# A change to a kernel

A Trainium2 kernel in raw Bass. Each change is traced through the code before it is run; then its result is given, and at the end why.

## The inputs

From the reference program:

~~~python
kernel_name = 'mk_adaln_d1_jaxref_r4_e0b12a'
_drawn_inputs = setup_inputs
def setup_inputs(seed: int=0):
    np.random.seed(seed)
    _w = jnp.asarray
    def _L0_attn_setup():
        import jax, jax.numpy as jnp
        import numpy as np
        key = jax.random.key(seed)
        k1, k2, k3 = jax.random.split(key, 3)
        N, S, D = (8, 512, 256)
        x = jax.random.normal(k1, (N, S, D), dtype=jnp.float32)
        std = np.sqrt(2.0 / D).astype(np.float32)
        w_lhs = jax.random.normal(k2, (1, 1, D), dtype=jnp.float32) * std
        w_rhs = jax.random.normal(k3, (1, 1, D), dtype=jnp.float32) * std
        return {'x': x, 'w_lhs': w_lhs, 'w_rhs': w_rhs}
    _L0_attn_in = _L0_attn_setup()
    def _L0_ffn_setup():
        import jax, jax.numpy as jnp
        import numpy as np
        HIDDEN = 256
        INTER = 1024
        key = jax.random.key(seed)
        k1, k2, k3, k4, k5 = jax.random.split(key, 5)
        hidden_states = jax.random.normal(k1, (4, 512, HIDDEN), dtype=jnp.float32)
        W1 = jax.random.normal(k2, (HIDDEN, INTER), dtype=jnp.float32) * (1.0 / np.sqrt(HIDDEN))
        b1 = jax.random.normal(k3, (INTER,), dtype=jnp.float32) * 0.02
        W2 = jax.random.normal(k4, (INTER, HIDDEN), dtype=jnp.float32) * (1.0 / np.sqrt(INTER))
        b2 = jax.random.normal(k5, (HIDDEN,), dtype=jnp.float32) * 0.02
        return {'hidden_states': hidden_states, 'W1': W1, 'b1': b1, 'W2': W2, 'b2': b2}
    _L0_ffn_in = _L0_ffn_setup()
    _L0_c = _w((lambda *s: np.random.randn(*s).astype(np.float32) * 0.05)(8, 256))
    _L0_wmod = _w((lambda *s: np.random.randn(*s).astype(np.float32) * 0.05)(256, 6 * 256) * 256 ** (-0.5))
    _d = {'L0_attn_x': _L0_attn_in['x'], 'L0_attn_w_lhs': _L0_attn_in['w_lhs'], 'L0_attn_w_rhs': _L0_attn_in['w_rhs'], 'L0_ffn_W1': _L0_ffn_in['W1'], 'L0_ffn_b1': _L0_ffn_in['b1'], 'L0_ffn_W2': _L0_ffn_in['W2'], 'L0_ffn_b2': _L0_ffn_in['b2'], 'L0_c': _L0_c, 'L0_wmod': _L0_wmod}
    _x0 = _d['L0_attn_x']
    _d['L0_attn_x'] = jax.random.normal(jax.random.fold_in(jax.random.key(seed), 1), (8, 1024, 256), dtype=_x0.dtype)
    del _x0
    return _d
def setup_inputs(seed=0):
    import zlib
    import numpy as np
    out = dict(_drawn_inputs(seed))
    spreads = {}
    factors = {'L0_attn_w_lhs': 8.0, 'L0_attn_w_rhs': 8.0, 'L0_ffn_b1': 8.0, 'L0_ffn_b2': 8.0}
    for name, (base, spread) in spreads.items():
        noise = np.random.default_rng([zlib.crc32(name.encode()), seed]).standard_normal(out[name].shape)
        drawn = base * np.exp(spread * noise) if base else spread * noise
        out[name] = jnp.asarray(drawn.astype(out[name].dtype))
    for name, factor in factors.items():
        out[name] = (out[name] * factor).astype(out[name].dtype)
    return out
~~~

## The kernel

This version passes the check below. Parts that the changes do not touch are left out, as marked.

~~~python
from contextlib import ExitStack
import concourse.bass as bass
from concourse import mybir
F32 = mybir.dt.float32
F32R = mybir.dt.float32r
ALU = mybir.AluOpType
ACT = mybir.ActivationFunctionType
AX = mybir.AxisListType
P = 128
EPS = 1e-5
BEFORE_STEPS = {
    "pe": """
        MA.0+ T0.0+ MF.1+ MF.0+ SA.0+ T0.1+
    """,
    "act": """
        MA.0+ T0.0+ T0.1+
    """,
    "dve": """
        L1.0+ SI.0+ N0.0+ L1.1+ T0.0+ N0.1+ T0.1+
    """,
    "pool": """
        L1.0+ N0.0+ L1.1+ N0.1+
    """,
    "sp": """
    """,
}
FIRST_STEPS = {
    "pe": """
        MF.2 MF.3 SC.0 SC.1 MD.0 SC.2 SC.3 SC.4 SC.5 MB.0 SC.6 SC.7 AU.0 AU.1 AV.0 WR.0 AV.1 MB.1 AV.2 AV.3 AV.4
        AV.5 AV.6 AV.7 TP.0
    """,
    "act": """
        WS.0 N1.0+ EU.0 EU.1 EU.2 EX.0 MC.0 EU.3 L1.0+ EX.1 EX.2 TH.0+ EX.3 N1.1+ EX.4 EX.5 RL.0+ EX.6 N2.0
        EX.7 TH.1+ RL.1+ T2.0
    """,
    "dve": """
        MF.0 WQ.0 SC.0 SC.1 L1.0+ SC.2 GA.0 SC.3 BH.0+ SC.4 SC.5 SU.0 SU.1 SC.6 SC.7 SU.2 SB.0 SB.1 SU.3 SB.2
        L1.1+ AV.0 SB.3 SB.4 AV.1 AV.2 BH.1+ SB.5 AV.3 TH.0+ SB.6 AV.4 SB.7 XG.0 AV.5 AV.6 TH.1+ AV.7 XG.1
        T2.0 VO.0
    """,
    "pool": """
        L1.0+ WS.0 XC.0 WQ.0 L1.1+ XC.1 XC.2 XC.3 L2.0 L2.1
    """,
    "sp": """
        GB.0 SH.0+ AM.0 XT.1+ RH.0+ SH.1+ RH.1+ X0.0+
    """,
}
SECOND_STEPS = {
    "pe": """
        SC.0 SC.1 F.0- SC.2 F.1- SC.3 F.2- SC.4 SC.5 G.0- F.3- F.4- SC.6 F.5- G.1- G.2- SC.7 F.6- G.3- F.7-
        G.4- G.5- G.6- G.7- F.8- F.9- F.10- G.8- F.11- AV.0 AV.1 F.12- F.13- G.9- AV.2 G.10- G.11- F.14- AV.3
        F.15- AV.4 AV.5 G.12- G.13- AV.6 AV.7 G.14- G.15-
    """,
    "act": """
        N2.1- VN.0 F.0- F.1- V.0 F.2- VN.1 F.3- T2.1- F.4- N1.0+ F.5- F.6- V.1 F.7- L1.0+ MP.0 F.8- F.9- EX.0
        SM.0 EX.1 SM.1 F.10- EX.2 F.11- N1.1+ EX.3 SM.2 TH.0+ F.12- MP.1 SM.3 F.13- EX.4 SM.4 EX.5 SM.5 TH.1+
        N2.0 EX.6 SM.6 EX.7 SM.7 F.14- F.15- MC.0 RL.0+ RL.1+ T2.0
    """,
    "dve": """
        SC.0 XG.2- B2.1- SC.1 XG.3- VL.0 SC.2 SC.3 ST.0 V.0 QT.0 SC.4 ST.1 VL.1 L1.0+ SC.5 ST.2 ST.3 T2.1-
        SC.6 SC.7 QT.1 MX.0 V.1 BH.0+ VP.0+ OUT.0- SB.0 SB.1 L1.1+ SB.2 SM.0 SM.1 SB.3 MX.1 MX.2 AV.0 AV.1
        SM.2 BH.1+ AV.2 XG.0 SB.4 SB.5 SM.3 TH.0+ SM.4 AV.3 SB.6 SM.5 AV.4 SB.7 B2.0 AV.5 SM.6 TH.1+ SM.7 AV.6
        AV.7 XG.1 OUT.1- T2.0
    """,
    "pool": """
        F.0- F.1- F.2- F.3- L1.0+ XC.0 F.4- XC.1 F.5- F.6- F.7- F.8- XC.2 F.9- L1.1+ F.10- F.11- L2.0 F.12-
        XC.3 F.13- F.14- F.15- L2.1
    """,
    "sp": """
        AM.0 GA.0- S2.1- X1.0 R2.1- XT.0+ QW.0 SW.0 QR.0 SR.0 SW.1 AS.0+ MW.0 SR.1 MR.0 XT.1+ QW.1 O0.0- GB.0
        SH.0+ QR.1 RH.0+ MW.1 MR.1 SH.1+ RH.1+ S2.0 R2.0 X0.0+ O1.0- O1.1-
    """,
}
STEPS = {
    "pe": """
        SC.0 SC.1 F.0- SC.2 SC.3 F.1- SC.4 F.2- F.3- G.0- SC.5 F.4- G.1- SC.6 SC.7 F.5- G.2- G.3- G.4- F.6-
        F.7- G.5- F.8- G.6- G.7- F.9- F.10- AV.0 F.11- G.8- F.12- AV.1 AV.2 G.9- AV.3 F.13- G.10- G.11- AV.4
        F.14- G.12- F.15- G.13- AV.5 AV.6 AV.7 G.14- G.15-
    """,
    "act": """
        N2.1- V.0 F.0- F.1- F.2- F.3- VN.1 F.4- T2.1- N1.0+ L1.0+ MC.0 V.1 F.5- F.6- F.7- MP.0 F.8- EX.0 EX.1
        SM.0 SM.1 F.9- F.10- EX.2 SM.2 EX.3 F.11- SM.3 TH.0+ MP.1 N1.1+ F.12- EX.4 SM.4 F.13- EX.5 SM.5 N2.0
        EX.6 TH.1+ SM.6 EX.7 RL.0+ SM.7 F.14- F.15- RL.1+ T2.0
    """,
    "dve": """
        B2.1- SC.0 XG.2- SC.1 XG.3- SC.2 ST.0 SC.3 QT.0 SC.4 ST.1 V.0 ST.2 L1.0+ ST.3 SC.5 VL.1 SC.6 SC.7 QT.1
        MX.0 T2.1- BH.0+ V.1 VP.0+ MX.1 SB.0 SB.1 OUT.0- SM.0 SB.2 SB.3 MX.2 SM.1 AV.0 L1.1+ SM.2 SM.3 AV.1
        AV.2 SB.4 BH.1+ AV.3 SB.5 SM.4 XG.0 SB.6 TH.0+ AV.4 SB.7 SM.5 B2.0 TH.1+ XG.1 SM.6 AV.5 SM.7 AV.6 AV.7
        OUT.1- T2.0
    """,
# ... lines 91 to 99 left out
LAST_STEPS = {
    "pe": """
        SC.0 SC.1 F.0- F.1- SC.2 SC.3 F.2- F.3- SC.4 SC.5 G.0- SC.6 SC.7 G.1- F.4- G.2- F.5- F.6- G.3- G.4-
        F.7- G.5- G.6- F.8- G.7- F.9- F.10- AV.0 G.8- F.11- AV.1 AV.2 G.9- F.12- F.13- AV.3 G.10- G.11- AV.4
        AV.5 F.14- G.12- F.15- G.13- AV.6 G.14- G.15- AV.7
    """,
    "act": """
# ... lines 107 to 110 left out
    "dve": """
        B2.1- SC.0 XG.2- XG.3- SC.1 ST.0 SC.2 ST.1 SC.3 QT.0 V.0 SC.4 SC.5 SC.6 ST.2 SC.7 QT.1 ST.3 VL.1 MX.0
        T2.1- V.1 MX.1 SB.0 SB.1 OUT.0- SM.0 SM.1 SB.2 SB.3 MX.2 AV.0 SM.2 AV.1 XG.0 AV.2 SB.4 SM.3 SB.5 AV.3
        SB.6 SM.4 SM.5 B2.0 AV.4 SB.7 AV.5 XG.1 SM.6 SM.7 AV.6 T2.0 OUT.1- AV.7
    """,
    "pool": """
# ... lines 117 to 124 left out
AFTER_STEPS = {
# ... lines 126 to 143 left out
    def __init__(self, orders, which, turn_base):
        suffixes = {"-": "prev", "+": "next"}
        self.steps = {}
        for engine, order in orders.items():
            self.steps[engine] = []
            for step in order.split():
                if suffixes.get(step[-1], "this") in which:
                    kind, number = step.rstrip("+-").split(".")
                    self.steps[engine].append((kind, int(number)))
        self.has = which
        self.turn_base = turn_base
        self.turns = [step for step in self.steps["dve"] if step[0] in ("TH", "T2")]
    def turn(self, b, kind, n):
        return self.turn_base(b) + self.turns.index((kind, n))
def phases(NB):
    made = {}
    def add(name, which, turn_base, steps):
        made[name] = Phase(steps, which, turn_base)
        return len(made[name].turns)
# ... lines 163 to 170 left out
def block_kernel(nc, x, w_lhs, w_rhs, W1, b1, W2, b2, cT, wmod, out):
    NB, ROWS, D = x.shape
    FF = W1.shape[1]
    T = ROWS // P
    DK = D // P
    FT = FF // P
    HR = ROWS // 2
    HT = T // 2
    QP = 32
    Q = P // QP
    RING = 3
    VW = D + 2
    VP = D + 4
    assert T == 8 and DK == 2 and FT == 8 and HR == 512 and NB >= 4
    NF = 2 * FT
    first_col = [P * j for j in range(T)]
    first_col[3], first_col[7] = 2 * P, 6 * P
    QCOLS = [(0, 1, 2), (1, 2, 3), (2, 3), (0, 3)]
    UPPER, TURNS = 26, 6
    PACKED = [0, 3, 6, 8]
    MAX_ORDER = [3, 0, 1, 2]
    PH = phases(NB)
    x_rows = x.rearrange("b (h t p) d -> b h p t d", p=P, h=2)
    out_rows = out.rearrange("b (h t p) d -> b h p t d", p=P, h=2)
    mod_rows = nc.dram_tensor("mod_rows", [NB, 4, D], F32, kind="Internal").ap()
    score_blocks = nc.dram_tensor("score_blocks", [2, P, Q * 2 * P], F32, kind="Internal").ap()
    quarter_blocks = nc.dram_tensor("quarter_blocks", [2, P, Q * TURNS * QP], F32, kind="Internal").ap()
    max_rows = nc.dram_tensor("max_rows", [2, P, HT], F32, kind="Internal").ap()
    block_rows = nc.dram_tensor("block_rows", [P, D * HT], F32, kind="Internal").ap()
    with ExitStack() as ctx:
        sb = lambda name, shape, dt=F32: ctx.enter_context(nc.sbuf_tensor(name, shape, dt))
        psum = lambda name, shape: ctx.enter_context(nc.psum_tensor(name, shape, F32))
        sem = lambda name: ctx.enter_context(nc.semaphore(name))
# ... lines 204 to 211 left out
        S = sb("S", [P, T, ROWS])
# ... lines 213 to 219 left out
        with nc.sbuf_tensor("W1_sb", [P, DK, FF], F32) as W1_sb, nc.sbuf_tensor("W2_sb", [P, FT, D], F32) as W2_sb:
            pass
        with nc.sbuf_tensor("stage", [P, 2, Q, HT, 2, QP], F32) as stage, \
                nc.sbuf_tensor("stage_lr", [P, T, P], F32) as stage_lr, nc.sbuf_tensor("soft", [P, RING, T, P], F32) as soft:
            stage_q = [q.rearrange("p a b -> p (a b)")[:, 0:Q * TURNS * QP] for q in (soft[:, RING - 1], stage_lr[:])]
        Phi, Plo = sb("Phi", [P, RING, T, P], F32R), sb("Plo", [P, RING, T, P], F32R)
        with nc.sbuf_tensor("L_first", [P, DK, ROWS], F32) as L_first, nc.sbuf_tensor("R_first", [P, DK, ROWS], F32) as R_first:
            pass
        Lhi, Llo = sb("Lhi", [P, DK, ROWS], F32R), sb("Llo", [P, DK, ROWS], F32R)
        Rhi, Rlo = sb("Rhi", [P, DK, ROWS], F32R), sb("Rlo", [P, DK, ROWS], F32R)
        with nc.sbuf_tensor("V_unsplit", [P, T, 2 * VP], F32) as V_unsplit:
            V_first = V_unsplit[:, :, VP:VP + VW]
        V = sb("V", [P, T, 2 * VP], F32R)
        sb("behind_V", [P, 96])
        x_cur = sb("x_cur", [P, T, D])
        x_mlp = sb("x_mlp", [P, T, D])
        ln_v, ln_t = sb("ln_v", [P, HT, D]), sb("ln_t", [P, HT, D])
        blocks = sb("blocks", [P, DK * Q * HT * QP])
        by_chunk = blocks[:].rearrange("p (q k t r) -> p k t q r", q=Q, t=HT, r=QP)
        by_feature = blocks[:].rearrange("p (i k t r) -> p k t i r", i=Q, t=HT, r=QP)
        featT = sb("featT", [P, DK, HR])
        hid = sb("hid", [P, 2, HR])
        hid_hi, hid_lo = sb("hid_hi", [P, RING, HR], F32R), sb("hid_lo", [P, RING, HR], F32R)
        h2hi, h2lo = sb("h2hi", [P, DK, ROWS], F32R), sb("h2lo", [P, DK, ROWS], F32R)
        stats, stats1 = sb("stats", [P, HT, 6]), sb("stats1", [P, HT, 6])
        mv1, nm1, rs1 = sb("mv1", [P, T, 2]), sb("nm1", [P, T]), sb("rs1", [P, T])
        mv2, nm2, rs2 = sb("mv2", [P, T, 2]), sb("nm2", [P, T]), sb("rs2", [P, T])
        var_eps, half_power = sb("var_eps", [P, HT]), sb("half_power", [P, HT])
        row_max, part_max = sb("row_max", [P, T]), sb("part_max", [P, 2, 4, HT])
        inv_sum = sb("inv_sum", [P, 1])
        nb1, nb2 = sb("nb1", [P, T]), sb("nb2", [P, T])
        mod_l, mod_r = sb("mod_l", [P, 2 * DK]), sb("mod_r", [P, 2 * DK])
        w_sign, w_abs, w_root = sb("w_sign", [P, 2, DK]), sb("w_abs", [P, 2, DK]), sb("w_root", [P, 2, DK])
        root_power, root, root_r, sign_r = sb("root_power", [P, 2, DK]), sb("root", [P, DK]), sb("root_r", [P, DK]), sb("sign_r", [P, DK])
        wmod_a = S[:, 7, :].rearrange("p (k n) -> p k n", k=DK)
        wmod_b = x_mlp[:].rearrange("p (k m) d -> p k (m d)", k=DK)
        cT_sb = hid[:, 0, 0:DK * NB].rearrange("p (k b) -> p k b", b=NB)
        siluT = hid[:, 0, 64:64 + DK * NB].rearrange("p (k b) -> p k b", b=NB)
        sig = hid[:, 1, 0:DK * NB].rearrange("p (k b) -> p k b", b=NB)
        sig1 = hid[:, 1, 64:64 + DK * NB].rearrange("p (k b) -> p k b", b=NB)
        sig2 = hid[:, 1, 128:128 + DK * NB].rearrange("p (k b) -> p k b", b=NB)
        signs = hid[:, 1, 256:256 + 2 * DK * NB].rearrange("p (m k b) -> p m k b", m=2, k=DK)
        mags = hid[:, 1, 320:320 + 2 * DK * NB].rearrange("p (m k b) -> p m k b", m=2, k=DK)
        row_cols = hid[:, 0, 256:256 + NB * 4 * DK]
        by_batch = hid[0:NB * 4 * DK, 0, 384:384 + P]
        score = [psum("score0", [P, ROWS]), psum("score1", [P, ROWS])]
        col = [psum("col0", [P, HR]), psum("col1", [P, HR])]
        acc = psum("acc", [P, 2, 2, D])
        mod_a_ps = score[1][:, 0:2 * DK * NB]
        mod_b_ps = acc[:, 0, 0, 0:4 * DK * NB]
        by_batch_ps = acc[0:NB * 4 * DK, 1, 0, 0:P]
        max_ps = score[1]
        max_in = [stage[:, 0].rearrange("p u v t r -> p (u v t r)")[:, 0:HR], s_flat[:, at:at + HR]]
        featT_ps = [[col[0][:], col[1][:]], [score[1][:, 0:HR], score[1][:, HR:ROWS]]]
        first_max = [col[0], col[1]]
        first_turn = [score[1][:, 0:HR], score[1][:, HR:ROWS]]
        last_acc = [score[t // 2][:, t % 2 * HR:t % 2 * HR + D] for t in range(HT)]
        av_ps = [score[0][:, 0:VW], score[0][:, HR:HR + VW]]
        c_in, scale_in, bias_in = sem("c_in"), sem("scale_in"), sem("bias_in")
        wmod_a_in, wmod_b_in, w_in = sem("wmod_a_in"), sem("wmod_b_in"), sem("w_in")
        mods_stored = sem("mods_stored")
        ln1_in = sem("ln1_in")
        x_in = [sem("x_in0"), sem("x_in1")]
        scale_mod_in, shift_mod_in, gb_b2_in, gb_in = sem("scale_mod_in"), sem("shift_mod_in"), sem("gb_b2_in"), sem("gb_in")
        stored = [sem("stored0"), sem("stored1")]
        passed = sem("passed")
        const_ready, pool_const = sem("const_ready"), sem("pool_const")
        silu_step, sig_step = sem("silu_step"), sem("sig_step")
        modT_mm, mod_mm, mod_step = sem("modT_mm"), sem("mod_mm"), sem("mod_step")
        row_cols_ready = sem("row_cols_ready")
        modT_ready, mods_ready = sem("modT_ready"), sem("mods_ready")
        w_hi_ready, w_ready = sem("w_hi_ready"), sem("w_ready")
        scores_done, scores_read = sem("scores_done"), sem("scores_read")
        parts_done = sem("parts_done")
        max_done, left_done, max_ready = sem("max_done"), sem("left_done"), sem("max_ready")
        max_stored, max_loaded = sem("max_stored"), sem("max_loaded")
        stage_done, stage_stored, scores_turned = sem("stage_done"), [sem("stage_stored0"), sem("stage_stored1")], [sem("scores_turned0"), sem("scores_turned1")]
        quarter_done, quarter_stored, quarter_turned = [[sem(f"quarter_{what}{h}") for h in range(2)] for what in ("done", "stored", "turned")]
        sub_done, exp_done, phi_done, plo_done = sem("sub_done"), sem("exp_done"), sem("phi_done"), sem("plo_done")
        sub_upper, exp_upper = sem("sub_upper"), sem("exp_upper")
        v_first = [sem("v_first0"), sem("v_first1")]
        featT_done, l_ready, r_ready = sem("featT_done"), sem("l_ready"), sem("r_ready")
        blocks_done, blocks_stored, turned, feat_mod = sem("blocks_done"), sem("blocks_stored"), sem("turned"), sem("feat_mod")
        mod_l_ready, mod_r_ready = sem("mod_l_ready"), sem("mod_r_ready")
        av_done, av_read, inv_ready = sem("av_done"), sem("av_read"), sem("inv_ready")
        av_scaled, x2_stats, x2_mv = sem("av_scaled"), sem("x2_stats"), sem("x2_mv")
        xc_done, xg_done = sem("xc_done"), sem("xg_done")
        ln1_stats, ln1_mv, ln1_eps, ln1_rstd, ln1_done = sem("ln1_stats"), sem("ln1_mv"), sem("ln1_eps"), sem("ln1_rstd"), sem("ln1_done")
        ln1_power, ln2_power = sem("ln1_power"), sem("ln2_power")
        ln2_eps, ln2_rstd, ln2_done = sem("ln2_eps"), sem("ln2_rstd"), sem("ln2_done")
        v_mean, v_ln, v_hi, v_done = sem("v_mean"), sem("v_ln"), sem("v_hi"), sem("v_done")
        col_done, col_read = sem("col_done"), sem("col_read")
        mod_a_ready, mod_b_ready = sem("mod_a_ready"), sem("mod_b_ready")
        feat_hi, feat_done, right_lo = sem("feat_hi"), sem("feat_done"), sem("right_lo")
        w_step, w_abs_ready, w_power, roots_ready = sem("w_step"), sem("w_abs_ready"), sem("w_power"), sem("roots_ready")
        hid_hi_done, hid_lo_done = sem("hid_hi_done"), sem("hid_lo_done")
        acc_first_done, acc_done, acc_mul, out_done = sem("acc_first_done"), sem("acc_done"), sem("acc_mul"), sem("out_done")
        last_lo_done, tile_done, tile_mul, tile_out, last_out = sem("last_lo_done"), sem("tile_done"), sem("tile_mul"), sem("tile_out"), sem("last_out")
        def wait(eng, semaphore, value):
            if not (isinstance(value, int) and value <= 0):
                eng.wait_ge(semaphore, value)
        def wait_apart(eng, semaphore, value):
            eng.wait_ge(semaphore, value)
            eng.sem_inc(passed, 1)
        def over_batches(eng, part):
            part(-1, PH["before"])
            part(0, PH["first"])
            part(1, PH["second"])
            with eng.Fori(2, NB - 1) as b:
                part(b, PH["middle"])
            part(NB - 1, PH["last"])
            part(NB, PH["after"])
        block = ctx.enter_context(nc.Block())
        @block.sync
        def _(sp):
            sp.sem_inc(stored[1], 16)
            wmod_rows = wmod.rearrange("(k p) n -> p k n", p=P)
            sp.dma_start(x_cur[:, 0:HT, :], x_rows[0, 0]).then_inc(x_in[0], 16)
            sp.dma_start(cT_sb, cT.rearrange("(k p) b -> p k b", p=P)).then_inc(c_in, 16)
            sp.dma_start(wmod_a, wmod_rows[:, :, 0:2 * D]).then_inc(wmod_a_in, 16)
            sp.dma_start(wl[:], w_lhs).then_inc(scale_in, 16)
            sp.dma_start(wr[:], w_rhs).then_inc(scale_in, 16)
            sp.dma_start(x_cur[:, HT:T, :], x_rows[0, 1]).then_inc(x_in[1], 16)
            sp.dma_start(wmod_b, wmod_rows[:, :, 2 * D:6 * D]).then_inc(wmod_b_in, 16)
            sp.dma_start(b1T[:], b1).then_inc(bias_in, 16)
            sp.dma_start(b2T[:], b2).then_inc(bias_in, 16)
            sp.dma_start(W1_sb[:], W1.rearrange("(k p) n -> p k n", p=P)).then_inc(w_in, 16)
            sp.dma_start(W2_sb[:], W2.rearrange("(i p) d -> p i d", p=P)).then_inc(w_in, 16)
            sp.dma_start(ln_t[:], x_rows[1, 0]).then_inc(ln1_in, 16)
            sp.wait_ge(mods_ready, 1)
            sp.dma_start(mod_rows.rearrange("b a (k c) -> (b a k) c", c=P), by_batch).then_inc(mods_stored, 16)
            sp.wait_ge(mods_stored, 16)
            def store_blocks(turn):
                sp.wait_ge(blocks_done, turn + 1)
                sp.dma_start(block_rows, blocks[:]).then_inc(blocks_stored, 16)
            def load_turned(turn, without_dma):
                sp.wait_ge(blocks_stored, 16 * (turn - without_dma) + 16)
                for q in range(Q):
                    cols = slice(q * DK * P, (q + 1) * DK * P)
                    sp.dma_start(blocks[q * QP:(q + 1) * QP, :].rearrange("a (i f) -> a i f", i=Q),
                                 block_rows[:, cols].rearrange("(i a) f -> a i f", a=QP)).then_inc(turned, 16)
            def part(b, ph):
                f = b - 1
                for kind, n in ph.steps["sp"]:
                    if kind == "AM":
                        if ph in (PH["first"], PH["second"]):
                            if ph is PH["second"]:
                                sp.wait_ge(av_read, T)
                            sp.dma_start(attn_mod[:, 0, :], mod_rows[b, 0, :].partition_broadcast(P)).then_inc(scale_mod_in, 16)
                        else:
                            sp.wait_ge(xc_done, T // 2 * b)
                        sp.dma_start(attn_mod[:, 1, :], mod_rows[b, 1, :].partition_broadcast(P)).then_inc(shift_mod_in, 16)
                    elif kind == "AS":
                        sp.wait_ge(v_ln, HT * 2 * b)
                        sp.dma_start(attn_mod[:, 0, :], mod_rows[b + 1, 0, :].partition_broadcast(P)).then_inc(scale_mod_in, 16)
                    elif kind == "GA":
                        sp.dma_start(gb_all[:], mod_rows[f, 2, :].partition_broadcast(P)).then_inc(gb_in, 16)
                    elif kind == "GB":
                        wait(sp, xg_done, T // 2 * b)
                        sp.dma_start(gb_b2[:], mod_rows[b, 3, :].partition_broadcast(P)).then_inc(gb_b2_in, 16)
                    elif kind == "S2":
                        store_blocks(ph.turn(b, "T2", n))
                    elif kind == "R2":
                        load_turned(ph.turn(b, "T2", n), 0 if ph is PH["first"] else 1)
                    elif kind == "SH":
                        store_blocks(ph.turn(b, "TH", n))
                    elif kind == "RH":
                        load_turned(ph.turn(b, "TH", n), 0 if ph is PH["first"] else 1)
                    elif kind == "SW":
                        sp.wait_ge(stage_done, HT * (b - 1) + 2 * n + 2)
                        sp.dma_start(score_blocks[n], stage[:, n].rearrange("p u v t r -> p (u v t r)")).then_inc(stage_stored[n], 16)
                    elif kind == "SR":
                        sp.wait_ge(stage_stored[n], 16 * b)
                        for u in range(Q):
                            sp.dma_start(lower[u * QP:(u + 1) * QP, n].rearrange("a u v t r -> a u (v t r)"),
                                         score_blocks[n][:, u * 2 * P:(u + 1) * 2 * P].rearrange("(u a) f -> a u f", a=QP)).then_inc(scores_turned[n], 16)
                    elif kind == "QW":
                        sp.wait_ge(quarter_done[n], b)
                        sp.dma_start(quarter_blocks[n], stage_q[n]).then_inc(quarter_stored[n], 16)
                    elif kind == "QR":
                        sp.wait_ge(quarter_stored[n], 16 * b)
                        for u in range(Q):
# ... lines 402 to 410 left out
                    elif kind == "XT":
                        if n == 1 and ph is not PH["first"]:
                            sp.wait_ge(v_ln, HT * (2 * b + 1))
                        else:
                            sp.wait_ge(blocks_done, ph.turn(b, "TH", 0) + 1 if n == 1 else ph.turn(b, "T2", 1) + 1)
                        sp.dma_start(ln_t[:], x_rows[b + 1, n]).then_inc(ln1_in, 16)
                    elif kind == "X1":
                        sp.wait_ge(xg_done, T // 2 * b)
                        sp.dma_start(x_cur[:, HT:T, :], x_rows[b, 1]).then_inc(x_in[1], 16)
                    elif kind == "X0":
                        sp.wait_ge(xg_done, T // 2 * b + 2)
                        if ph is PH["first"]:
                            sp.wait_ge(ln2_done, 1)
                        sp.dma_start(x_cur[:, 0:HT, :], x_rows[b + 1, 0]).then_inc(x_in[0], 16)
                    elif kind == "O0":
                        sp.wait_ge(out_done, 4 * f + 2)
# ... lines 427 to 446 left out
        def _(pe):
            def wmod_part(kk, m, start, width):
                staged, at = (wmod_a, m * D) if m < 2 else (wmod_b, (m - 2) * D)
                return staged[:, kk, at + start:at + start + width]
            def keep_busy(count):
                for _ in range(count):
                    nc.tensor.matmul(score[0][:, 0:P], ident[:], ident[:], start=True, stop=True)
            def modulation_by_feature(part, modT):
                for k in range(DK):
                    for kk in range(DK):
                        last = nc.tensor.matmul(modT[:, k * NB:(k + 1) * NB], wmod_part(kk, part, k * P, P), siluT[:, kk, :],
                                                start=(kk == 0), stop=(kk == DK - 1))
                return last
            def part(b, ph):
# ... lines 461 to 484 left out
                for kind, n in ph.steps["pe"]:
                    if kind == "SC":
                        if ph is PH["first"] and n == 0:
                            pe.wait_ge(l_ready, 2 * DK)
# ... lines 489 to 525 left out
                            else:
                                o = score[n % 2][:, HR:HR + len(quarter) * P]
                            for kk in range(DK):
                                if not right:
                                    hi, lo = Rhi[:, kk, HR:ROWS], Rlo[:, kk, HR:ROWS]
                                elif n % HT == HT - 1:
                                    whole = slice(n // HT * HR, (n // HT + 1) * HR)
                                    hi, lo = [r[:, kk, whole].rearrange("p (c q) -> p c q", q=P)[:, ::HT - 1, :] for r in (Rhi, Rlo)]
                                else:
                                    cols = slice(lo_tile * P, (lo_tile + len(quarter)) * P)
                                    hi, lo = Rhi[:, kk, cols], Rlo[:, kk, cols]
                                nc.tensor.matmul(o, Lhi[:, kk, tile], hi, start=(kk == 0), stop=False)
                                nc.tensor.matmul(o, Lhi[:, kk, tile], lo, start=False, stop=False)
                                last = nc.tensor.matmul(o, Llo[:, kk, tile], hi, start=False, stop=(kk == DK - 1))
                        last.then_inc(scores_done, 1)
                    elif kind == "F":
                        half, it = n // FT, n % FT
                        if it == 0:
                            pe.wait_ge(feat_done, DK * (ph.turn_base(b) + half))
                        pe.wait_ge(col_read, NF * f + n + 1)
                        tile, cols = slice(it * P, (it + 1) * P), slice(half * HR, (half + 1) * HR)
                        for kk in range(DK):
                            nc.tensor.matmul(col[n % 2][:], W1hi[:, kk, tile], h2hi[:, kk, cols], start=(kk == 0), stop=False)
                            nc.tensor.matmul(col[n % 2][:], W1hi[:, kk, tile], h2lo[:, kk, cols], start=False, stop=False)
                            last = nc.tensor.matmul(col[n % 2][:], W1lo[:, kk, tile], h2hi[:, kk, cols], start=False, stop=(kk == DK - 1))
                        last.then_inc(col_done, 1)
                    elif kind == "G":
                        second_layer(n)
                    elif kind == "GT":
                        pe.wait_ge(hid_lo_done, NF * f + NF - 1)
                        pe.wait_ge(hid_hi_done, NF * f + NF)
                        for t in range(HT):
                            o, cols = last_acc[t], slice(t * P, (t + 1) * P)
                            for i in (NF - 2, NF - 1):
                                slot, it = i % RING, i % FT
                                nc.tensor.matmul(o, hid_hi[:, slot, cols], W2hi[:, it, :], start=False, stop=False, skip_group_check=True)
                                nc.tensor.matmul(o, hid_hi[:, slot, cols], W2lo[:, it, :], start=False, stop=False, skip_group_check=True)
                                if i == NF - 1 and t == 0:
                                    pe.wait_ge(last_lo_done, 1)
                                last = nc.tensor.matmul(o, hid_lo[:, slot, cols], W2hi[:, it, :], start=False, stop=(it == FT - 1), skip_group_check=True)
                            last.then_inc(tile_done, 1)
                    elif kind == "MA":
                        pe.wait_ge(pool_const, 2)
                        keep_busy(16)
                        pe.wait_ge(silu_step, 1)
                        pe.wait_ge(wmod_a_in, 16)
                        for at, m in enumerate((1, 0)):
                            last = modulation_by_feature(m, mod_a_ps[:, at * DK * NB:(at + 1) * DK * NB])
                        last.then_inc(modT_mm, 1)
                    elif kind == "T0":
                        pe.wait_ge(v_first[n], HT)
                        if n == 1:
                            pe.wait_ge(modT_ready, 2)
                        for kk in range(DK):
                            for t in range(HT):
                                last = nc.tensor.transpose(featT_ps[n][kk][:, t * P:(t + 1) * P], V_first[:, n * HT + t, kk * P:(kk + 1) * P], ident[:])
                            last.then_inc(featT_done, 1)
                        if n == 0:
                            keep_busy(3)
                    elif kind == "SA":
                        pe.wait_ge(l_ready, DK)
                        pe.wait_ge(r_ready, DK)
                        for kk in range(DK):
                            nc.tensor.matmul(score[0][:, 0:HR], L_first[:, kk, 0:P], R_first[:, kk, 0:HR], start=(kk == 0), stop=(kk == DK - 1))
                    elif kind == "MF":
                        pe.wait_ge(wmod_b_in, 16)
                        last = modulation_by_feature((4, 3, 2, 5)[n], mod_b_ps[:, n * DK * NB:(n + 1) * DK * NB])
                        if n == 3:
                            last.then_inc(modT_mm, 1)
                    elif kind == "MD":
                        pe.wait_ge(row_cols_ready, 1)
                        nc.tensor.transpose(by_batch_ps, row_cols, ident[:]).then_inc(mod_mm, 1)
                    elif kind == "WR":
                        pe.wait_ge(w_ready, 2)
                    elif kind == "MB":
                        pe.wait_ge(scores_read, T * b + HT * (n + 1))
                        for j in range(n * HT, (n + 1) * HT):
                            o = first_max[n][:, j % HT * P:(j % HT + 1) * P]
                            last = nc.tensor.transpose(o, row_max[:, j:j + 1].broadcast_to([P, P]), ident[:])
                        last.then_inc(max_done, 1)
                    elif kind == "TP":
                        pe.wait_ge(ln2_done, 1)
                        for kk in range(DK):
                            for t in range(HT):
                                last = nc.tensor.transpose(first_turn[kk][:, t * P:(t + 1) * P], ln_t[:, t, kk * P:(kk + 1) * P], ident[:])
                            last.then_inc(featT_done if kk == 0 else blocks_done, 1)
                    elif kind == "AU":
                        if n == 0:
                            pe.wait_ge(scores_read, T - 1)
                        pe.wait_ge(exp_upper, n + 1)
                        for t in range(HT):
                            nc.tensor.matmul(av_ps[n], S[:, t, n * P:(n + 1) * P], V_first[:, t, :], start=(t == 0), stop=False)
                    elif kind == "AV":
                        if n >= 2:
                            pe.wait_ge(av_read, T * b + n - 1)
                        slot, o = n % RING, av_ps[n % 2]
                        if ph is PH["first"]:
                            upper = n < 2
                            if not upper and n < HT:
                                pe.wait_ge(exp_upper, n + 1)
                            for t in range(HT if upper else 0, T):
                                if t == (HT if n < HT else 0):
                                    pe.wait_ge(exp_done, n + 1)
                                last = nc.tensor.matmul(o, S[:, t, n * P:(n + 1) * P], V_first[:, t, :], start=(t == 0), stop=(t == T - 1))
                            last.then_inc(av_done, 1)
                            continue
                        pe.wait_ge(phi_done, T * (b - 1) + n + 1)
                        if n == 0:
                            pe.wait_ge(v_done, 2 * b)
                        for t in range(T):
                            nc.tensor.matmul(o, Phi[:, slot, t, :], V[:, t, 0:VW], start=(t == 0), stop=False)
                            nc.tensor.matmul(o[:, 0:D], Phi[:, slot, t, :], V[:, t, VP:VP + D], start=False, stop=False)
                        pe.wait_ge(plo_done, T * (b - 1) + n + 1)
                        for t in range(T):
                            last = nc.tensor.matmul(o, Plo[:, slot, t, :], V[:, t, VP:VP + VW], start=False, stop=(t == T - 1))
                        last.then_inc(av_done, 1)
            over_batches(pe, part)
        @block.scalar
        def _(act):
            act.wait_ge(c_in, 16)
            nc.scalar.activation(sig, cT_sb, ACT.Exp, scale=-1.0).then_inc(sig_step, 1)
            act.sem_inc(col_read, 2)
            def part(b, ph):
                f = b - 1
                for kind, n in ph.steps["act"]:
# ... lines 651 to 696 left out
                    elif kind == "WS":
                        act.wait_ge(bias_in, 32)
                        act.wait_ge(w_in, 32)
                        nc.scalar.activation(W1hi[:], W1_sb[:], ACT.Copy).then_inc(w_hi_ready, 1)
                        nc.scalar.activation(W2hi[:], W2_sb[:], ACT.Copy).then_inc(w_hi_ready, 1)
                    elif kind == "L1" and n == 0:
                        nc.scalar.activation(mod_a[:], mod_cols[:, b + 1, 0:2 * DK], ACT.Copy).then_inc(mod_a_ready, 1)
                    elif kind == "MA":
                        act.wait_ge(modT_mm, 1)
                        modT = mod_a_ps.rearrange("p (n b) -> p b n", b=NB)
# ... lines 707 to 710 left out
                        for kk in range(DK):
                            nc.scalar.activation(mod_l[:, kk::DK], mod_cols[:, 0, kk:2 * DK:DK], ACT.Copy, scale=wl[:, kk:kk + 1]).then_inc(mod_l_ready, 1)
                    elif kind == "T0":
                        cols = slice(n * HR, (n + 1) * HR)
                        if n == 0:
# ... lines 716 to 726 left out
                    elif kind == "VN":
                        act.wait_ge(x_in[n], 16 * (b + 1))
                        act.wait_ge(ln1_rstd, 2 * b + n + 1)
                        wait(act, v_done, 2 * b + n - 2)
                        for t in range(HT):
                            i = n * HT + t
                            nc.scalar.activation(ln_v[:, t, :], x_cur[:, i, :], ACT.Identity, scale=rs1[:, i:i + 1], bias=nb1[:, i:i + 1]).then_inc(v_mean, 1)
                    elif kind == "V":
                        act.wait_ge(v_ln, HT * (2 * b + n - 1))
# ... lines 736 to 762 left out
                    elif kind == "N2":
# ... lines 764 to 771 left out
                        for t in range(HT):
                            i = n * HT + t
                            last = nc.scalar.activation(ln_t[:, t, :], x_cur[:, i, :], ACT.Identity, scale=rs2[:, i:i + 1], bias=nb2[:, i:i + 1])
                        last.then_inc(ln2_done, 1)
            over_batches(act, part)
        @block.vector
        def _(dve):
            V_ = nc.vector
# ... lines 780 to 784 left out
            def silu():
                dve.wait_ge(sig_step, 1)
                V_.tensor_scalar(sig1, sig, 1.0, None, ALU.add).then_inc(sig_step, 1)
                dve.wait_ge(sig_step, 2)
                V_.reciprocal(sig2, sig1).then_inc(sig_step, 1)
                dve.wait_ge(sig_step, 3)
                V_.tensor_tensor(siluT, cT_sb, sig2, ALU.mult).then_inc(silu_step, 1)
            def modulation_by_feature(first, modT):
                modT = modT.rearrange("p (n b) -> p b n", b=NB)
                for n in range(2):
                    V_.tensor_scalar(mod_cols[:, :, (first + n) * DK:(first + n + 1) * DK], modT[:, :, n * DK:(n + 1) * DK],
                                     1.0 - n, None, ALU.add).then_inc(modT_ready, 1)
# ... lines 797 to 814 left out
            def part(b, ph):
                f = b - 1
                for kind, n in ph.steps["dve"]:
                    if kind == "SC":
                        if ph is PH["first"] and n == 7:
                            dve.wait_ge(modT_mm, 1)
# ... lines 821 to 903 left out
                    elif kind == "SM":
                        dve.wait_ge(phi_done, T * (b - 1) + n + 1)
                        V_.tensor_tensor(Plo[:, n % RING, :, :], soft[:, n % RING, :, :],
                                         Phi[:, n % RING, :, :].bitcast(F32), ALU.subtract).then_inc(plo_done, 1)
                    elif kind == "AV":
                        e, product = T * b + n + 1, av_ps[n % 2][:, 0:D]
                        dve.wait_ge(av_done, e)
# ... lines 911 to 918 left out
                        if ph is PH["first"]:
                            V_.tensor_tensor(x_cur[:, n, :], product, x_cur[:, n, :], ALU.add).then_inc(av_read, 1)
                        else:
                            V_.scalar_tensor_tensor(x_cur[:, n, :], product, inv_sum[:], x_cur[:, n, :], ALU.mult, ALU.add).then_inc(av_read, 1)
                        dve.wait_ge(av_read, e)
                        V_.bn_stats(stats[:, n % HT, :], x_cur[:, n, :]).then_inc(x2_stats, 1)
                        wait_apart(dve, x2_stats, e)
                        V_.bn_aggr(mv2[:, n, :], stats[:, n % HT, :]).then_inc(x2_mv, 1)
                    elif kind == "MF":
                        dve.wait_ge(modT_mm, 2)
                        dve.wait_ge(bias_in, 32)
# ... lines 930 to 934 left out
                    elif kind == "L1":
                        e = HT * (2 * b + 2 + n)
                        wait(dve, ln1_mv, e)
                        if ph is PH["before"]:
                            dve.wait_ge(x_in[n], 16)
                        else:
                            dve.wait_ge(ln1_in, 16 * (2 * b + n + 1))
                        for t in range(HT):
                            source = x_cur[:, n * HT + t, :] if ph is PH["before"] else ln_t[:, t, :]
                            V_.bn_stats(stats1[:, t, :], source).then_inc(ln1_stats, 1)
                        for t in range(HT):
# ... lines 946 to 949 left out
                    elif kind == "N0":
                        dve.wait_ge(ln1_rstd, n + 1)
                        for i in range(n * HT, n * HT + 2):
                            V_.tensor_scalar(V_first[:, i, 0:D], x_cur[:, i, :], nm1[:, i:i + 1], rs1[:, i:i + 1], ALU.add, ALU.mult).then_inc(v_first[n], 1)
                    elif kind == "T0":
                        cols = slice(n * HR, (n + 1) * HR)
                        if n == 0:
# ... lines 957 to 1041 left out
                    elif kind == "XG":
                        batch = b if n < 2 else f
                        if n in (0, 2):
                            wait(dve, stored[n // 2], 16 * batch if n == 0 else 32 * batch + 16)
                            dve.wait_ge(gb_b2_in, 16 * (batch + 1))
                        V_.tensor_tensor(x_mlp[:, 2 * n:2 * n + 2, :], x_cur[:, 2 * n:2 * n + 2, :],
                                        gb_b2[:].unsqueeze(1).broadcast_to([P, 2, D]), ALU.add).then_inc(xg_done, 1)
            over_batches(dve, part)
        @block.gpsimd
        def _(pool):
            G = nc.gpsimd
# ... lines 1053 to 1057 left out
            def statistics(mv, nm, rs, nb, h, eps_done, power_done, rstd_done, count):
                tiles = slice(h * HT, (h + 1) * HT)
                G.tensor_scalar(nm[:, tiles], mv[:, tiles, 0], -1.0, 0.0, ALU.mult, ALU.add)
                G.tensor_scalar(var_eps[:], mv[:, tiles, 1], 1.0, EPS, ALU.mult, ALU.add).then_inc(eps_done, 1)
                pool.wait_ge(eps_done, count)
                G.tensor_tensor(rs[:, tiles], var_eps[:], half_power[:], ALU.pow).then_inc(power_done, 1)
                pool.wait_ge(power_done, count)
                G.tensor_tensor(nb[:, tiles], nm[:, tiles], rs[:, tiles], ALU.mult).then_inc(rstd_done, 1)
            def part(b, ph):
                f = b - 1
                for kind, n in ph.steps["pool"]:
# ... lines 1069 to 1084 left out
                    elif kind == "N0":
                        pool.wait_ge(ln1_rstd, n + 1)
                        for i in range(n * HT + 2, (n + 1) * HT):
                            G.tensor_scalar(V_first[:, i, 0:D], x_cur[:, i, :], nm1[:, i:i + 1], rs1[:, i:i + 1], ALU.add, ALU.mult).then_inc(v_first[n], 1)
                    elif kind == "WQ":
                        pool.wait_ge(w_abs_ready, 3)
# ... lines 1091 to 1104 left out
                    elif kind == "XC":
                        if n == 0:
                            pool.wait_ge(shift_mod_in, 16 * (b + 1))
                        pair = x_cur[:, 2 * n:2 * n + 2, :]
                        if ph is PH["first"]:
                            pool.wait_ge(v_first[n // 2], HT)
                        else:
                            if n == 0 and ph is not PH["second"]:
                                pool.wait_ge(x_in[0], 16 * (b + 1))
                            pool.wait_ge(v_ln, HT * (2 * b + n // 2 - 1))
                        G.tensor_tensor(pair, pair, attn_mod[:, 1:2, :].broadcast_to([P, 2, D]), ALU.add).then_inc(xc_done, 1)
            over_batches(pool, part)
def kernel(L0_attn_x, L0_attn_w_lhs, L0_attn_w_rhs, L0_ffn_W1, L0_ffn_b1, L0_ffn_W2, L0_ffn_b2, L0_c, L0_wmod):
# ... lines 1118 to 1120 left out
    def by_feature(v):
        return np.ascontiguousarray(np.asarray(v).reshape(-1, P).T)
# ... lines 1123 to 1134 left out
    args = [nc.dram_tensor(name, a.shape, mybir.dt.from_np(a.dtype), kind="ExternalInput").ap() for name, a in arrays.items()]
    out = nc.dram_tensor("out", arrays["x"].shape, F32, kind="ExternalOutput").ap()
# ... lines 1137 to 1140 left out
~~~

## The check

Each version is built for the chip and then run in the instruction-level simulator with its race detector on. The run must end, and the outputs must be finite and agree with the reference within bounds. A version can fail by a data race, a semaphore race, a deadlock, NaN or inf, wrong values, a read of memory that it has not written, or a refusal by the build. The simulator fills memory that was never written with NaN and refuses most reads of bytes that still belong to an earlier tile.

## Change 1, to the kernel above

~~~diff
--- before.py
+++ after.py
@@ -10,7 +10,7 @@
 EPS = 1e-5
 BEFORE_STEPS = {
     "pe": """
-        MA.0+ T0.0+ MF.1+ MF.0+ SA.0+ T0.1+
+        MA.0+ T0.0+ MF.1+ MF.2+ SA.0+ T0.1+
     """,
     "act": """
         MA.0+ T0.0+ T0.1+
@@ -26,7 +26,7 @@
 }
 FIRST_STEPS = {
     "pe": """
-        MF.2 MF.3 SC.0 SC.1 MD.0 SC.2 SC.3 SC.4 SC.5 MB.0 SC.6 SC.7 AU.0 AU.1 AV.0 WR.0 AV.1 MB.1 AV.2 AV.3 AV.4
+        MF.0 MF.3 SC.0 SC.1 MD.0 SC.2 SC.3 SC.4 SC.5 MB.0 SC.6 SC.7 AU.0 AU.1 AV.0 WR.0 AV.1 MB.1 AV.2 AV.3 AV.4
         AV.5 AV.6 AV.7 TP.0
     """,
     "act": """
@@ -337,10 +337,11 @@
             sp.dma_start(x_cur[:, 0:HT, :], x_rows[0, 0]).then_inc(x_in[0], 16)
             sp.dma_start(cT_sb, cT.rearrange("(k p) b -> p k b", p=P)).then_inc(c_in, 16)
             sp.dma_start(wmod_a, wmod_rows[:, :, 0:2 * D]).then_inc(wmod_a_in, 16)
+            sp.dma_start(x_cur[:, HT:T, :], x_rows[0, 1]).then_inc(x_in[1], 16)
+            sp.dma_start(wmod_b[:, :, 0:2 * D], wmod_rows[:, :, 2 * D:4 * D]).then_inc(wmod_b_in, 16)
             sp.dma_start(wl[:], w_lhs).then_inc(scale_in, 16)
             sp.dma_start(wr[:], w_rhs).then_inc(scale_in, 16)
-            sp.dma_start(x_cur[:, HT:T, :], x_rows[0, 1]).then_inc(x_in[1], 16)
-            sp.dma_start(wmod_b, wmod_rows[:, :, 2 * D:6 * D]).then_inc(wmod_b_in, 16)
+            sp.dma_start(wmod_b[:, :, 2 * D:4 * D], wmod_rows[:, :, 4 * D:6 * D]).then_inc(wmod_b_in, 16)
             sp.dma_start(b1T[:], b1).then_inc(bias_in, 16)
             sp.dma_start(b2T[:], b2).then_inc(bias_in, 16)
             sp.dma_start(W1_sb[:], W1.rearrange("(k p) n -> p k n", p=P)).then_inc(w_in, 16)
@@ -581,14 +582,14 @@
                                 last = nc.tensor.transpose(featT_ps[n][kk][:, t * P:(t + 1) * P], V_first[:, n * HT + t, kk * P:(kk + 1) * P], ident[:])
                             last.then_inc(featT_done, 1)
                         if n == 0:
-                            keep_busy(3)
+                            keep_busy(1)
                     elif kind == "SA":
                         pe.wait_ge(l_ready, DK)
                         pe.wait_ge(r_ready, DK)
                         for kk in range(DK):
                             nc.tensor.matmul(score[0][:, 0:HR], L_first[:, kk, 0:P], R_first[:, kk, 0:HR], start=(kk == 0), stop=(kk == DK - 1))
                     elif kind == "MF":
-                        pe.wait_ge(wmod_b_in, 16)
+                        pe.wait_ge(wmod_b_in, 16 if n in (1, 2) else 32)
                         last = modulation_by_feature((4, 3, 2, 5)[n], mod_b_ps[:, n * DK * NB:(n + 1) * DK * NB])
                         if n == 3:
                             last.then_inc(modT_mm, 1)
~~~

### Trace

1. The diff, hunk by hunk.
 - BEFORE_STEPS "pe": `MF.0+` becomes `MF.2+`. This touches `mod_b_ps` in `acc` and `wmod_b`.
 - FIRST_STEPS "pe": `MF.2` becomes `MF.0`.
 - sync queue: the `x_cur[:, HT:T, :]` load moves ahead of `wl` and `wr`. The `wmod_b` load is split into column halves 0:512 and 512:1024, each adding 16 to `wmod_b_in`. The first half goes ahead of `wl`, the second after `wr`.
 - T0: `keep_busy(3)` becomes `keep_busy(1)`, on `score[0]`.
 - MF: the wait is 16 for n in (1, 2) and 32 for n in (0, 3).

2. Which half does each MF read? `(4, 3, 2, 5)[n]` gives part 3 for n=1 and part 2 for n=2. `wmod_part` uses `(m - 2) * D`, so n=1 reads from column 256 and n=2 from column 0. With k in 0..1 and P=128, they cover 256..511 and 0..255, all in the first half. n=0 is part 4, columns 512..767, and n=3 is part 5, columns 768..1023, both in the second half. The pairing of steps with waits is by intent right.

3. Shapes. `wmod_b` is `x_mlp` seen as [128, 2, 1024], so `[:, :, 0:512]` and `[:, :, 512:1024]` are [128, 2, 512]. The DRAM sides are `wmod_rows[:, :, 512:1024]` and `[:, :, 1024:1536]`, the same shape within 1536 columns. Dim 0 remains the partitions. The two destinations are disjoint and together cover what the old load wrote.

4. Does the new MF order disturb PSUM? Slice n of `mod_b_ps` is still `n * DK * NB:(n + 1) * DK * NB`, whatever the order. Each k group runs kk=0 with start and kk=1 with stop before the next group opens. As the Trainium skill's PSUM page says, a start matmul clears bits over the bank and leaves data, so finished groups keep their sums. MF.3 is still the last of the four and carries `modT_mm`, and matmuls complete in program order. DVE's `dve.wait_ge(modT_mm, 2)` therefore still covers all slices.

5. Do fewer warm-up matmuls matter? `keep_busy` writes `score[0][:, 0:P]` and increments nothing. The later SA write to `score[0]` begins with `start=(kk == 0)` on the same engine. No count depends on the three.

6. Do the moved loads break a consumer? `x_in[1]` is its own semaphore with one load of 16 at this point. `scale_in` still gets two increments, both from `wl` and `wr`; its gate is in left-out lines, and neither the total nor the destinations changed. `x_mlp` is next written by DVE XG, which comes after DVE's MF.0 wait on `modT_mm` 2, so the weights are not overwritten early.

7. What can satisfy `pe.wait_ge(wmod_b_in, 16 ...)` at MF.1? The sync engine issues the first half, `wl`, `wr`, then the second half. No `wait_ge` stands between them; the first sync wait is `sp.wait_ge(mods_ready, 1)`, much later. Both halves can thus be in flight on one semaphore that starts at 0.

8. Can the value 16 be reached without the first half complete? Each load is spread over engines, each giving +1. The slowest non-unit dim is 128 on both sides, so k=16. If 12 engines have finished the first half and 4 have also finished the second, the count is 12+4=16 while four shares of the first half are missing. The skill's DMA page names exactly this case: two DMAs in flight on one semaphore can satisfy a wait meant for the earlier one, and completion is not FIFO per issuing engine.

9. Does something else hold the PE back? Before MF.1 it waits on `pool_const` 2, `silu_step`, `wmod_a_in` 16 and `v_first[0]` HT. None of these follows from completion of the first half of `wmod_b`, nor keeps the second half from being issued. In the old code one DMA fed this semaphore, and 16 was its whole increment. MF.2 repeats the same wait.

10. Is the wait of 32 sound? Two loads give exactly 32, so MF.0 and MF.3 see both halves whole. It is reachable, since the second half is issued unconditionally; no deadlock arises.

11. Weighing. Pairing, shapes, PSUM groups and totals hold. The fault is the intermediate wait of 16 on a semaphore fed by two unordered loads. It leaves the MF.1 and MF.2 reads of `wmod_b` without a proven order after their write as well, but the ambiguous wait itself comes first. Values would probably be right on a usual schedule, so the race detector is expected to report it, as a semaphore race, with a data race as the lesser possibility.

Verdict before the run: it fails with a semaphore race (chance of passing: 10 in 100).

### Result

The version failed with a semaphore race.

~~~text
SemaphoreRace: PE (I-492) waits for semaphore $104 wmod_b_in >= 16, which can be met by SP (I-57) (incremented it to 16) and also by SP (I-60) (incremented it to 32): on hardware the wait may pass after either.
~~~

## Trying a fix

Steps 7 and 8 found this fault. I-492 is the PE wait `wmod_b_in >= 16` in `MF`; I-57 and I-60 are the SP loads of the two `wmod_b` halves, reaching 16 and 32. Each half needs its own completion semaphore; restoring one load would undo the split.

~~~diff
--- before.py
+++ after.py
@@ -278,4 +278,5 @@
         c_in, scale_in, bias_in = sem("c_in"), sem("scale_in"), sem("bias_in")
         wmod_a_in, wmod_b_in, w_in = sem("wmod_a_in"), sem("wmod_b_in"), sem("w_in")
+        wmod_b_late_in = sem("wmod_b_late_in")
         mods_stored = sem("mods_stored")
         ln1_in = sem("ln1_in")
@@ -342,5 +343,5 @@
             sp.dma_start(wl[:], w_lhs).then_inc(scale_in, 16)
             sp.dma_start(wr[:], w_rhs).then_inc(scale_in, 16)
-            sp.dma_start(wmod_b[:, :, 2 * D:4 * D], wmod_rows[:, :, 4 * D:6 * D]).then_inc(wmod_b_in, 16)
+            sp.dma_start(wmod_b[:, :, 2 * D:4 * D], wmod_rows[:, :, 4 * D:6 * D]).then_inc(wmod_b_late_in, 16)
             sp.dma_start(b1T[:], b1).then_inc(bias_in, 16)
             sp.dma_start(b2T[:], b2).then_inc(bias_in, 16)
@@ -590,5 +591,5 @@
                             nc.tensor.matmul(score[0][:, 0:HR], L_first[:, kk, 0:P], R_first[:, kk, 0:HR], start=(kk == 0), stop=(kk == DK - 1))
                     elif kind == "MF":
-                        pe.wait_ge(wmod_b_in, 16 if n in (1, 2) else 32)
+                        pe.wait_ge(wmod_b_in if n in (1, 2) else wmod_b_late_in, 16)
                         last = modulation_by_feature((4, 3, 2, 5)[n], mod_b_ps[:, n * DK * NB:(n + 1) * DK * NB])
                         if n == 3:
~~~

Each semaphore now has one load and one full count of 16, so either wait proves its own half landed. `MF.1` and `MF.2` read only the first half, `MF.0` and `MF.3` only the second. All four precede the `modT_mm` increment that gates reuse of `x_mlp`. One more semaphore should fit. The remaining risk is a left-out user of `wmod_b_in` or a fault hidden behind the first; both look unlikely. Chance of passing: 90 in 100.

The patched version passed the check.

The run confirms that no wait in the patched version is ambiguous to the simulator; the version was not run on a chip. The patch cures the fault and keeps the split, the order and the early start of `MF.1` and `MF.2`. "Each half needs its own completion semaphore" is too strong: `pe.wait_ge(wmod_b_in, 32)` at every `MF` would also be sound, but would give up that start. So would an SP wait for `wmod_b_in` to reach 16 before the second half is issued, since the second load's increments would then come after those that the wait for 16 counts. That no left-out line uses `wmod_b_in` was a guess.

## Why change 1 failed

The rule is on the Trainium skill's DMA page: while two DMAs that share a semaphore may both be in flight, only their full total shows that either has landed. In the kernel before the change, one DMA fed `wmod_b_in`, so its wait for 16 asked for the whole increment.

The result can also go wrong on a chip. The same page says that a later DMA's early engine completions can fill the count, with stale data observed on trn2. `MF.1` or `MF.2` could then multiply weights that have not all landed (not run).

The trace in hindsight. The verdict before the run was right. Steps 7 and 8 decided it, and both hold. The total of 32 in step 10 agrees with the message. The passing run of the patched version, which keeps the reordered MF steps, the split load and `keep_busy(1)`, supports steps 2 to 6 together in the simulator; no hunk was run alone. Step 6 left the gate on `scale_in` to left-out lines. Step 11 named a possible early read of `wmod_b`, which the message does not report; the patched version lacks it, because each half has its own semaphore.

To carry over. When one load is split into several DMAs so that a consumer can start on the first part, check whether they share a semaphore: a wait below the total is unsound while the part that it counts and a later one may both be in flight. A wait for one part alone is sound with a semaphore of its own, or with the later DMAs issued only after that part has landed or after the wait has passed.
